# A change to a kernel

A Trainium2 kernel in raw Bass. Each change is traced through the code before it is run; then its result is given, and at the end why.

## The inputs

From the reference program:

~~~python
kernel_name = 'mk_early_fusion_embed_d2_tok_img768_r4_225593'
~~~

The reference program's inputs, by name, type and shape:

~~~text
x: float32 [32, 3, 64, 64]
x_txt: int32 [32, 32]
L0_tok_gamma: float32 [3840]
L0_tok_beta: float32 [3840]
L0_tok_W1: float32 [3840, 384]
L0_tok_b1: float32 [384]
L0_tok_W2: float32 [384, 192]
L0_tok_b2: float32 [192]
L0_txt_basin_coords: float32 [32000, 64]
L0_txt_proj_w: float32 [192, 64]
L0_txt_norm_w: float32 [192]
L0_attn_qkv_w: float32 [576, 192]
L0_attn_qkv_b: float32 [576]
L0_attn_proj_w: float32 [192, 192]
L0_attn_proj_b: float32 [192]
L0_attn_scale: float32 []
L0_attn_riem_scale: float32 []
L0_attn_grass_scale: float32 []
L0_attn_conv_w: float32 [12, 36]
L0_attn_conv_b: float32 [12]
L0_attn_bn_gamma: float32 [12]
L0_attn_bn_beta: float32 [12]
L0_attn_bn_mean: float32 [12]
L0_attn_bn_var: float32 [12]
L0_ffn_f_know: float32 [128, 192, 128]
L0_ffn_r_know: float32 [128, 128, 192]
L0_ffn_W_fk: float32 [192, 64]
L0_ffn_b_fk: float32 [64]
L0_ffn_W_rk: float32 [192, 64]
L0_ffn_b_rk: float32 [64]
L0_ffn_emb_fk: float32 [128, 64]
L0_ffn_emb_rk: float32 [128, 64]
L1_attn_proj_w: float32 [192, 192]
L1_attn_proj_b: float32 [192]
L1_ffn_phi: float32 [192, 64, 1]
L1_ffn_scale: float32 [1]
L1_ffn_w1: float32 [64, 192, 768]
L1_ffn_b1: float32 [64, 768]
L1_ffn_w2: float32 [64, 768, 192]
L1_ffn_b2: float32 [64, 192]
~~~

## The kernel

This version passes the check below. Parts that the changes do not touch are left out, as marked.

~~~python
from contextlib import ExitStack
import numpy as np
import concourse.bass as bass
from concourse import mybir
F32 = mybir.dt.float32
I32 = mybir.dt.int32
U32 = mybir.dt.uint32
ALU = mybir.AluOpType
ACT = mybir.ActivationFunctionType
X = mybir.AxisListType.X
B = 32
SEQ = 48
PATCHES, TEXT = 16, 32
TOK = B * SEQ
D = 192
HALF = 96
PAIR = 2 * SEQ
PAIRS = B // 2
HEADS, HD = 12, 16
HEADS_2 = HEADS // 2
GROUPS, GH = 4, 3
HID = 384
RING = 15
KCH = 30
LN_EPS = 1e-5
VOCAB, BASIN = 32000, 64
RCH = SEQ // 8
NEUR = 128
RANK = 128
TOPK = 4
FT = TOK // 128
SLOT = 64
BLOCKS = 224
EPT = 4
assert BLOCKS >= TOPK * TOK // SLOT + NEUR - 1
SLOTS, SHID = 64, 768
HCH = SHID // 128
class Steps:
    def __init__(self, eng, sem, base=0, turn=None, per=0):
        self.eng, self.sem, self.n, self.base, self.turn, self.per = eng, sem, 0, base, turn, per
    def value(self, n):
        return self.base + n if self.turn is None else self.turn * self.per + (self.base + n)
    def then(self, ins):
        self.mark(ins)
        self.eng.wait_ge(self.sem, self.value(self.n))
    def mark(self, ins):
        ins.then_inc(self.sem, 1)
        self.n += 1
    def wait(self):
        self.eng.wait_ge(self.sem, self.value(self.n))
def embed(nc, t, h_tok, gathered):
    with ExitStack() as ctx:
        def sb(name, shape, dt=F32):
            return ctx.enter_context(nc.sbuf_tensor(name, shape, dt))
        def pb(name, shape, dt=F32):
            return ctx.enter_context(nc.psum_tensor(name, shape, dt))
        phase = Phase(nc, ctx)
        sem = phase.sem
        quad = sb("quad", [128, 10, 4, 3, B])
        side = sb("side", [128, 8, 5, 3, B])
        sqr = sb("sqr", [128, 8, 4, 3, B])
# ... lines 62 to 67 stand in the diff
        st = [sb(f"st{i}", [128, 2, 16, B]) for i in range(4)]
        g1c1 = sb("g1c1", [128, 3, 2])
        b1 = sb("b1", [128, 3])
        w2 = sb("w2", [128, 3, D])
# ... lines 72 to 75 left out
        eps = sb("eps", [128, 2])
        ids = sb("ids", [128, 8], I32)
        idf = sb("idf", [128, 2, 8])
        idc = sb("idc", [128, 8], I32)
        rows = sb("rows", [128, 8, BASIN])
        rowsT = sb("rowsT", [BASIN, 2, 512])
        projT = sb("projT", [BASIN, D])
        normw = sb("normw", [128, D])
        txt = sb("txt", [128, 8, D])
# ... lines 85 to 96 stand in the diff
            "clamped", "txT", "txT_sb", "tx_ps", "tx_ss", "tx_std", "tx_sb"))
        tx_free = sem("tx_free")
        def patches(k):
            s, c, qy = k // 6, k // 2 % 3, k % 2
            if s < 3:
                y0 = 1 + qy + (0, -1, 1)[s]
                return quad[:, y0:y0 + 7:2, :, c, :]
            x0 = s - 3
            return side[:, qy:qy + 7:2, x0:x0 + 4, c, :]
        scope = ctx.enter_context(ExitStack())
# ... lines 107 to 129 stand in the diff
            nc.gpsimd.memset(eps[:, 1:2], 1e-8)
            nc.gpsimd.memset(ident[:], 0.0).then_inc(consts, 1)
            pool.wait_ge(consts, 1)
            nc.gpsimd.affine_select(out=half1[:, 0, :], in_=half1[:, 0, :], compare_op=ALU.is_ge, fill=0.0, base=63,
                                    pattern=[[0, 128]], channel_multiplier=-1)
            nc.gpsimd.affine_select(out=half1[:, 1, :], in_=half1[:, 1, :], compare_op=ALU.is_ge, fill=0.0, base=-64,
                                    pattern=[[0, 128]], channel_multiplier=1)
            nc.gpsimd.affine_select(out=ident[:], in_=ident[:], compare_op=ALU.not_equal, fill=1.0, base=0,
                                    pattern=[[-1, 128]], channel_multiplier=1).then_inc(consts, 1)
            pool.wait_ge(clamped, 1)
            for i in range(8):
                nc.gpsimd.indirect_dma_start(rows[:, i, :], None, t["basin"],
                                             bass.IndirectOffsetOnAxis(idc[:, i:i + 1], 0)).then_inc(gathered[i // 4], 16)
# ... lines 143 to 157 stand in the diff
                    for n in range(2):
                        src = psS[2 * side_ + n][:].rearrange("p (y x b) -> p y x b", y=4, x=4)
# ... lines 160 to 170 stand in the diff
                                     bias=g1c1[:, m, 1:2]).then_inc(acted, 1)
        @block.tensor
        def _(pe):
            pe.wait_ge(consts, 2)
            for stat in range(2):
# ... lines 176 to 178 left out
                for side_ in range(2):
                    for n in range(2):
# ... lines 181 to 199 stand in the diff
                    pe.wait_ge(sums_free, 2)
                else:
                    pe.wait_ge(txT_sb, g)
# ... lines 203 to 205 left out
                for i in range(4):
                    n = 4 * g + i
                    if i == 0:
                        pe.wait_ge(txT_sb, g + 1)
                    if n >= 3:
# ... lines 211 to 216 stand in the diff
                for m in range(3):
                    last = nc.tensor.matmul(psS[gh][:, 0:D], hid[:, m, 128 * gh:128 * gh + 128], w2[:, m, :],
                                            start=(m == 0), stop=(m == 2))
                last.then_inc(img_ps, 1)
# ... lines 221 to 226 stand in the diff
            ch.then(nc.vector.tensor_tensor(idf[:, 0, :], idf[:, 0, :], idf[:, 1, :], ALU.add))
            nc.vector.tensor_scalar(idc[:], idf[:, 0, :], 0.0, float(VOCAB - 1), ALU.max,
                                    ALU.min).then_inc(clamped, 1)
            v.wait_ge(x_in, 48)
            nc.vector.tensor_reduce(csum[:, 0], quad[:, 1:9].rearrange("p y x c b -> p (y x) b c"), X,
                                    ALU.add).then_inc(sums_in, 1)
# ... lines 233 to 244 stand in the diff
            def grid(a, stat):
                return a[:, stat].rearrange("p (y x) b -> p y x b", y=4)
            def add(dst, a, b):
# ... lines 248 to 263 left out
            for dy in (0, 1):
                for dx in (-1, 2):
                    add(s, of(s), at(dy, dx))
                    ch.wait()
            ch.then(nc.vector.scalar_tensor_tensor(out=s[:], in0=c0[:], scalar=3.0, in1=s[:], op0=ALU.mult,
                                                   op1=ALU.add))
            ch.then(nc.vector.tensor_tensor(c0[:, 0], s[:, 0], s[:, 0], ALU.mult))
# ... lines 271 to 292 stand in the diff
            v.wait_ge(main, KCH)
# ... lines 294 to 304 left out
class Phase:
    def __init__(self, nc, ctx):
        self.nc, self.ctx, self.sems = nc, ctx, []
    def sem(self, name):
        self.sems.append(self.ctx.enter_context(self.nc.semaphore(name)))
        return self.sems[-1]
# ... lines 311 to 313 left out
            def _(sp):
                for sem in self.sems:
                    sp.sem_clear(sem)
def spread(a, n):
    return a.unsqueeze(a.ndim).to_broadcast(list(a.shape) + [n])
# ... lines 319 to 327 left out
def prepare(nc, t, keep, h_tok, m_dram):
    with ExitStack() as ctx:
        def sb(name, shape, dt=F32):
            return ctx.enter_context(nc.sbuf_tensor(name, shape, dt))
        phase = Phase(nc, ctx)
        sem = phase.sem
# ... lines 334 to 337 left out
        xn = qk2[:, 2:4].rearrange("p a (r d) -> p (a r) d", d=D)
        stats = sb("stats", [HALF, 4, PAIRS])
        eps = sb("eps2", [HALF, 1])
# ... lines 341 to 343 left out
        NM = 2 * GH
# ... lines 345 to 347 left out
        w, w2 = sb("wv", [128, NM, HD]), sb("wv2", [128, NM])
# ... lines 349 to 354 left out
        h_in, w_in, c_in, dve, ln_sq, ln_std, eps_set = (sem(n) for n in (
            "h_in2", "w_in2", "c_in", "dve2", "ln_sq", "ln_std", "eps_set"))
        xn_ready, x_ps, x_sb, st_sb, f_ps, f_sb, q_ps, q_sb = (sem(n) for n in (
            "xn_ready", "x_ps", "x_sb", "st_sb", "f_ps", "f_sb", "q_ps", "q_sb"))
# ... lines 359 to 364 left out
        block = scope.enter_context(nc.Block())
        @block.gpsimd
        def _(pool):
            nc.gpsimd.memset(keep["Mbd"][:], 0.0)
            nc.gpsimd.memset(ones1[:], 1.0).then_inc(ones_set, 1)
        @block.sync
        def _(sp):
            sp.dma_start(h[:], h_tok.rearrange("(r b) s d -> (b s) r d", b=2)).then_inc(h_in, 16)
            for dst, src in ((wg, "wqk_groups"), (bg, "bqk_groups"), (ident, "ident")):
                sp.dma_start(dst[:], t[src]).then_inc(w_in, 16)
            for dst, src in ((wqk, "wqk"), (bqk, "bqk"), (headsum, "headsum"), (rowmask, "rowmask"), (wv_, "wv"), (bv, "bv")):
                sp.dma_start(dst[:], t[src]).then_inc(c_in, 16)
            sp.wait_ge(m_ready, 1)
            sp.dma_start(m_dram, M[:]).then_inc(m_out, 16)
            sp.wait_ge(m_out, 16)
# ... lines 380 to 492 left out
        def _(v):
# ... lines 494 to 510 left out
            for j in range(HD):
                L, C = SEQ - j, HD - 1 - j
# ... lines 513 to 570 left out
        def sb(name, shape, dt=F32):
            return ctx.enter_context(nc.sbuf_tensor(name, shape, dt))
        phase = Phase(nc, ctx)
        sem = phase.sem
        qkT, v_all, kn4, qn4c, Mbd, ident, oT = (keep[n] for n in ("qkT", "v_all", "kn4", "qn4c", "Mbd", "ident", "oT"))
        mask6 = sb("mask6", [HALF, HEADS_2])
        mix, mixr, scl, bncol = sb("mix", [128, 3, HALF]), sb("mixr", [128, 2, HALF]), sb("scl", [128, 3]), sb("bncol", [HALF, 5])
        inv, bias, eps = sb("inv", [HALF, 2]), sb("bias", [HALF, 1]), sb("eps4", [128, 2])
# ... lines 579 to 585 left out
        aq, sq, wq = (sb(n, [128, 2, RCH * SEQ]) for n in ("aq", "sq4", "wq"))
# ... lines 587 to 589 left out
        psS = ctx.enter_context(nc.psum_tensor("psSc", [128, 2, 2, 512], F32))
# ... lines 591 to 601 left out
        block = scope.enter_context(nc.Block())
# ... lines 603 to 607 left out
        def _(sp):
            for dst, src in ((mask6, "mask6"), (mix, "mix"), (bncol, "bncol")):
                sp.dma_start(dst[:], t[src]).then_inc(q["c_in4"], 16)
            for dst, src in ((mixr, "bnrow"), (scl, "scales")):
                sp.dma_start(dst[:], t[src].partition_broadcast(128)).then_inc(q["c_in4"], 16)
            for half in range(2):
                for h in range(HEADS_2):
                    g, m = divmod(HEADS_2 * half + h, GH)
                    sp.dma_start(Mbd[HD * h:HD * h + HD, half, :, HD * h:HD * h + HD],
                                 m_dram[B * g:B * g + B, m].rearrange("b a c -> a b c")).then_inc(q["m_in"], 16)
            sp.wait_ge(q["zeros"], 1)
            for dram in to_clear:
                rows = dram.rearrange("(p r) d -> p (r d)", p=128)
                for n in range(0, rows.shape[1], CLEAR):
                    sp.dma_start(rows[:, n:n + CLEAR], zeros[:]).then_inc(q["cleared"], 16)
            sp.wait_ge(q["cleared"], 16 * sum(dram.shape[0] * dram.shape[1] // (128 * CLEAR) for dram in to_clear))
# ... lines 624 to 902 left out
def route(nc, t, keep, xn_dram):
    with ExitStack() as ctx:
        def sb(name, shape, dt=F32):
            return ctx.enter_context(nc.sbuf_tensor(name, shape, dt))
# ... lines 907 to 913 stand in the diff
        emb, emb2, est = sb("emb", [128, 2, 64]), sb("emb2", [128, 2, 64]), sb("est", [128, 3, 2])
        embT, fT = sb("embT", [128, 128]), sb("fT", [128, TOK])
        upper, iota = sb("upper", [128, 128]), sb("iota", [128, BLOCKS])
        L, prod = sb("L", [128, FT, 2, NEUR]), sb("prod5", [128, FT, 2, NEUR])
        O = [sb(f"O{k}", [128, FT, 2, NEUR]) for k in range(TOPK)]
        cum = sb("cum", [128, FT, 2 * NEUR])
        red, vals, idx, idf = (sb("red", [128, 2, 2 * FT]), sb("vals", [128, 2 * FT, 8]),
                               sb("idx", [128, 2 * FT, 8], U32), sb("idf5", [128, 2 * FT, TOPK]))
        posf = sb("posf", [128, 2 * FT, TOPK])
        cnt, cnti, nbf = sb("cnt", [128, 2]), sb("cnti", [128, 2, 2], I32), sb("nbf", [128, 2])
        nbw, start, endc = sb("nbw", [128, 2, NEUR]), sb("start", [128, 2 * NEUR]), sb("endc", [128, 2])
# ... lines 925 to 931 stand in the diff
        scope = ctx.enter_context(ExitStack())
# ... lines 933 to 939 stand in the diff
            sp.dma_start(xn_dram.rearrange("(r p) d -> p r d", p=PAIR), sq[:]).then_inc(q["xn_out"], 16)
            sp.wait_ge(q["xn_out"], 16)
            sp.dma_start(xr[:], xn_dram.rearrange("(t p) d -> p t d", p=128)).then_inc(q["xr_in"], 16)
            sp.wait_ge(q["xr_in"], 16)
        @block.tensor
        def _(pe):
            pe.wait_ge(q["c_in"], 7 * 16)
            pe.wait_ge(q["set_up"], 1)
            for g in range(8):
                if g >= 4:
                    pe.wait_ge(q["h_sb"], g - 3)
# ... lines 951 to 959 stand in the diff
            pe.wait_ge(q["xn"], 1)
# ... lines 961 to 987 left out
            nc.tensor.matmul(ps[4][:, 1:2], cum[:, FT - 1, NEUR:], ones[:, 0:1], start=True, stop=True).then_inc(q["c_ps"], 1)
# ... lines 989 to 993 left out
            nc.tensor.matmul(ps[6][:, 0:2], ident[:], nbf[:], start=False, stop=True).then_inc(q["en_ps"], 1)
# ... lines 995 to 1008 left out
        def _(act):
# ... lines 1010 to 1021 left out
            for n in range(3):
                act.wait_ge(q["f_ps"], n + 1)
                nc.scalar.activation(fT[:, 512 * n:512 * n + 512], ps[5 + n][:], ACT.Identity,
                                     bias=bf[:]).then_inc(q["f_sb"], 1)
            for g in range(6):
                act.wait_ge(q["l_ps"], g + 1)
                nc.scalar.activation(L[:, 4 * (g // 2):4 * (g // 2) + 4, g % 2, :],
# ... lines 1029 to 1034 stand in the diff
            ch = Steps(v, q["dve"])
            ch.then(op.memset(ones[:], 1.0))
            op.memset(eps[:], LN_EPS).then_inc(q["set_up"], 1)
            v.wait_ge(q["c_in"], 7 * 16)
            ch.then(op.tensor_tensor(emb2[:], emb[:], emb[:], ALU.mult))
            op.tensor_reduce(est[:, 0], emb2[:], X, ALU.add).then_inc(q["e_sq"], 1)
            v.wait_ge(q["e_std"], 1)
# ... lines 1042 to 1047 stand in the diff
                op.tensor_tensor(hh, hh, ps[g % 4][0:HALF, 0:2 * D].rearrange("p (r d) -> p r d", r=2),
                                 ALU.add).then_inc(q["h_sb"], 1)
            v.wait_ge(q["h_sb"], 8)
            centred(nc, ch, q["ln_sq"], q["ln_std"], h[:], xc[:], sq[:], stats)
            op.tensor_tensor(sq[:], xc[:], spread(stats[:, 3], D), ALU.mult).then_inc(q["xn"], 1)
            v.wait_ge(q["l_sb"], 6)
            rows = L[:].rearrange("p t f e -> p (t f) e")
            prod3 = prod[:].rearrange("p t f e -> p (t f) e")
# ... lines 1056 to 1069 stand in the diff
            ch.then(op.tensor_scalar(red[:, 0], red[:, 0], 1e-8, None, ALU.add))
# ... lines 1071 to 1082 stand in the diff
            for i in range(1, FT):
                ch.then(op.tensor_tensor(cum[:, i, :], cum[:, i - 1, :], by_tile[:, i], ALU.add))
            op.memset(red[:, 0, 0:1], 0.0).then_inc(q["cums"], 1)
            v.wait_ge(q["c_ps"], 1)
# ... lines 1087 to 1090 left out
            op.tensor_copy(nbw[:], spread(nbf[:], NEUR)).then_inc(q["nb"], 1)
# ... lines 1092 to 1097 left out
            last.then_inc(q["gts"], 1)
            for i in range(FT):
# ... lines 1100 to 1116 stand in the diff
    PPT = 2 * PPG
    BPP = 2 * BPT
    TURNS = BLOCKS // (PPT * BPP)
    assert BLOCKS % (PPT * BPP) == 0
    with ExitStack() as ctx:
        def sb(name, shape, dt=F32):
            return ctx.enter_context(nc.sbuf_tensor(f"{name}_b{bank}", shape, dt))
        rows_in, pos, w4, eid, ident = (keep[n] for n in ("rows_in", "pos", "w4", "eid", "ident"))
        xb = [sb(f"xb{g}", [TILE, GRP, w_in]) for g in range(2)]
        yb = [sb(f"yb{g}", [TILE, GRP, w_out]) for g in range(2)]
# ... lines 1127 to 1137 stand in the diff
        scope = ctx.enter_context(ExitStack())
        block = scope.enter_context(nc.Block())
        @block.gpsimd
        def _(pool):
            for i in range(FT):
                for k in range(TOPK):
                    nc.gpsimd.indirect_dma_start(slots_in, bass.IndirectOffsetOnAxis(pos[:, 2 * i + bank, k:k + 1], 0),
                                                 rows_in[:, i, 0:w_in], None).then_inc(scat, 16)
            for g in range(2):
                pool.wait_ge(st[g], 16 * TURNS)
            for k in range(TOPK):
                for i in range(FT):
                    nc.gpsimd.indirect_dma_start(got[:, i, k, :], None, slots_out,
                                                 bass.IndirectOffsetOnAxis(pos[:, 2 * i + bank, k:k + 1], 0)).then_inc(gath[k], 16)
        def load_w(eng, turn, p, part):
            for u in range(p * BPP + part * BPT, p * BPP + (part + 1) * BPT):
                e = eng.value_load(eid[0:1, bass.ds(turn * (PPT * BPP) + (u + bank * BLOCKS), 1)])
                eng.dma_start(wb[u][:], weights[bass.ds(e, 1)].rearrange("e (c p) n -> p (e c) n", p=HW)).then_inc(w_ld[p], 16)
        @block.sync
        def _(sp):
# ... lines 1158 to 1163 stand in the diff
            for g in range(2):
                load_x(0, g)
            with sp.Fori(0, TURNS - 1) as i:
                for p in range(PPT):
                    if p % PPG == PPG - 1:
                        sp.wait_ge(t_ps, i * PPT + (p + 1))
                        load_x(i + 1, p // PPG)
                    sp.wait_ge(y_ps, i * PPT + (p + 1))
                    load_w(sp, i + 1, p, 0)
        @block.tensor
        def _(pe):
# ... lines 1175 to 1235 left out
        def _(v):
            def turn(i, first=False):
                for p in range(PPT):
                    v.wait_ge(y_ps, i * PPT + (p + 1))
                    if p % PPG == 0 and not first:
                        v.wait_ge(st[p // PPG], i * 16)
                    b0 = 2 * (p % PPG)
                    nc.vector.tensor_copy(yb[p // PPG][:, b0:b0 + 2, :].rearrange("p j n -> p (j n)"),
                                          psO[p][:, 0:2 * w_out]).then_inc(y_sb, 1)
            turn(0, first=True)
            with v.Fori(0, TURNS - 1) as i:
                turn(i + 1)
            for k in range(TOPK):
# ... lines 1249 to 1255 stand in the diff
                        nc.vector.scalar_tensor_tensor(out=out, in0=got[:, i, k, :], scalar=w, in1=out, op0=ALU.mult,
                                                       op1=ALU.add).then_inc(acc, 1)
        scope.close()
        phase.clear()
def slots(nc, t, keep, ffn_dram, y_dram, out):
    with ExitStack() as ctx:
        def sb(name, shape, dt=F32):
            return ctx.enter_context(nc.sbuf_tensor(name + "_s", shape, dt))
# ... lines 1264 to 1270 stand in the diff
        C, cred = sb("C", [HALF, PAIRS, SLOTS]), sb("cred", [HALF, 2, PAIRS])
# ... lines 1272 to 1276 left out
        w1 = [sb(f"w1{u}", [HALF, EPT * 2, SHID]) for u in range(2)]
        w2 = [sb(f"w2{u}", [128, EPT * HCH, D]) for u in range(2)]
        b1, b2 = sb("b1", [128, SLOTS, HCH]), sb("b2", [128, D])
        hrow, hT = sb("hrow", [128, 2, HALF * 4]), sb("hT", [128, HCH, EPT, B])
        yall = sb("yall", [128, SLOTS // EPT, D])
# ... lines 1282 to 1288 stand in the diff
        w1_ld, w2_ld = ([phase.sem(f"sl_w{n}{u}") for u in range(2)] for n in (1, 2))
# ... lines 1290 to 1292 left out
        block = scope.enter_context(nc.Block())
        def bank(i, rows, cols):
            return ps[i][0:rows, 0:cols]
        @block.sync
        def _(sp):
            sp.dma_start(sq[:], ffn_dram.rearrange("(r p) d -> p r d", p=PAIR)).then_inc(q["h_in"], 16)
            for dst, src in ((phi, "phi"), (own, "own"), (b1, "slot_b1")):
# ... lines 1300 to 1307 stand in the diff
                sp.dma_start(w2[u][:], t["slot_w2"][bass.ds(n, EPT)].rearrange("e (c p) n -> p (e c) n", p=128)).then_inc(w2_ld[u], 16)
# ... lines 1309 to 1331 left out
        def _(pool):
            def stage(j, u):
                nc.gpsimd.tensor_copy(xst[u][:], xsT[:, :, bass.ds(j * EPT, EPT), :]).then_inc(q["xst"], 1)
            pool.wait_ge(q["xs_sb"], 8)
            stage(0, 0)
            stage(1, 1)
            with pool.Fori(0, TURNS // 2 - 1) as i:
                for u in range(2):
                    pool.wait_ge(q["h_ps"], i * 2 + (u + 1))
                    stage(i * 2 + (u + 2), u)
# ... lines 1342 to 1440 left out
        def _(act):
            act.wait_ge(q["set_up"], 1)
            act.wait_ge(q["p_ps"], 1)
# ... lines 1444 to 1451 stand in the diff
                nc.scalar.activation(xT[:, half, 384 * r:384 * r + 384], bank(g % 4, HALF, 384), ACT.Copy).then_inc(q["x_sb"], 1)
            flat = dT[:].rearrange("p b m -> p (b m)")
            for n in range(3):
                act.wait_ge(q["lt_ps"], n + 1)
# ... lines 1456 to 1477 left out
        def _(v):
            op = nc.vector
# ... lines 1480 to 1494 stand in the diff
            op.scalar_tensor_tensor(out=phi[:], in0=phi[:], scalar=scl[:, 0:1],
# ... lines 1496 to 1503 stand in the diff
            op.tensor_tensor(dT[:], dT[:], spread(dred[:, 0], SEQ), ALU.subtract).then_inc(q["d_sub"], 1)
            v.wait_ge(q["ln_sb"], 2)
            ch.then(op.tensor_reduce(cred[:, 0], C[:], X, ALU.max))
            op.tensor_tensor(C[:], C[:], spread(cred[:, 0], SLOTS), ALU.subtract).then_inc(q["c_sub"], 1)
# ... lines 1508 to 1559 left out
def build(nc, t):
    def dram(name, *shape):
        return nc.dram_tensor(name, shape, F32).ap()
    h_tok, m_dram, xn_dram = dram("h_tok", B, SEQ, D), dram("m_dram", 128, GH, HD, HD), dram("xn_dram", TOK, D)
    x_slots, f_slots = dram("x_slots", BLOCKS * SLOT, D), dram("f_slots", BLOCKS * SLOT, RANK)
    g_slots, r_slots = dram("g_slots", BLOCKS * SLOT, RANK), dram("r_slots", BLOCKS * SLOT, D)
    ffn_dram, y_dram = dram("ffn_dram", TOK, D), dram("y_dram", SLOTS, B, D)
    with ExitStack() as ctx:
        gathered = [ctx.enter_context(nc.semaphore(f"gathered{g}")) for g in range(2)]
        scat = [ctx.enter_context(nc.semaphore(f"scattered{bank}")) for bank in range(2)]
        gath = [[ctx.enter_context(nc.semaphore(f"routed_in{bank}_{k}")) for k in range(TOPK)] for bank in range(2)]
        embed(nc, t, h_tok, gathered)
        def hold(scope, *tensors):
            for name, shape, dt in tensors:
                keep[name] = scope.enter_context(nc.sbuf_tensor("keep_" + name, shape, dt))
        keep = {}
        hold(ctx, ("h", [HALF, PAIRS, D], F32), ("ident", [128, 128], F32), ("xT", [HALF, 2, TOK], F32))
        with ExitStack() as outer:
# ... lines 1578 to 1584 left out
            with ExitStack() as scope:
                hold(scope, ("pos", [128, 2 * FT, TOPK], I32), ("w4", [128, 2 * FT, TOPK], F32), ("eid", [1, 2 * BLOCKS], I32),
# ... lines 1587 to 1596 stand in the diff
                        sp.dma_start(ffn_dram.rearrange("(t p) d -> p t d", p=128), ffn[:]).then_inc(ffn_out, 16)
                        sp.wait_ge(ffn_out, 16)
        slots(nc, t, keep, ffn_dram, y_dram, t["out"])
def lay_out(a):
    x = a["x"].reshape(B, 3, 8, 8, 4, 2, 8)
    w1 = a["L0_tok_W1"].reshape(5, 3, 2, 8, 2, 8, HID)
    gb = np.stack([a["L0_tok_gamma"], a["L0_tok_beta"]], -1).reshape(5, 3, 2, 8, 2, 8, 2)
    def features(w):
        w = np.concatenate([w[:3], w[3:, :, :, :, ::-1]])
        return w.transpose(4, 3, 5, 0, 1, 2, 6).reshape(128, KCH, -1)
    out = {
# ... lines 1608 to 1613 stand in the diff
        "text_ids": a["x_txt"].reshape(8, 128).T,
# ... lines 1615 to 1635 left out
    out |= {
# ... lines 1637 to 1640 left out
        "bv": a["L0_attn_qkv_b"][2 * D:].reshape(1, D),
        "mix": mix.reshape(128, 3, HALF),
# ... lines 1643 to 1649 stand in the diff
        "upper": np.triu(np.ones((128, 128), np.float32), 1),
        "iota": np.tile(np.arange(BLOCKS, dtype=np.float32), (128, 1)),
# ... lines 1652 to 1675 left out
~~~

## The check

Each version is built for the chip and then run in the instruction-level simulator with its race detector on. The run must end, and the outputs must be finite and agree with the reference within bounds. A version can fail by a data race, a semaphore race, a deadlock, NaN or inf, wrong values, a read of memory that it has not written, or a refusal by the build. The simulator fills memory that was never written with NaN and refuses most reads of bytes that still belong to an earlier tile.

## Change 1, to the kernel above

~~~diff
--- before.py
+++ after.py
@@ -62,6 +62,7 @@
         w1 = sb("w1", [128, KCH, HID])
         w1g = sb("w1g", [128, RING, HID])
         gb = sb("gb", [128, KCH, 2])
+        gsum, gsel = sb("gsum", [128, HID]), sb("gsel", [128, 2])
         csum = sb("csum", [128, 2, 32, B])
         half1 = sb("half1", [128, 2, 128])
         qstat = sb("qstat", [128, 2, 10, 10, B])
@@ -85,12 +86,14 @@
         txsq = sb("txsq", [128, D])
         rms = sb("rms", [128, 3, 8])
         psH = [pb(f"psH{m}", [128, 512]) for m in range(3)]
-        psC = pb("psC", [128, 3, 2])
+        psP = pb("psP", [128, 512])
+        psC = psP[:, HID:HID + 6].rearrange("p (m s) -> p m s", m=3)
         psS = [pb(f"psS{i}", [128, 512]) for i in range(4)]
         x_in, w1_in, s_in, id_in = sem("x_in"), [sem(f"w1_in{i}") for i in range(3)], sem("s_in"), sem("id_in")
         pads, consts = sem("pads"), sem("consts")
         squared, sums_in, sums_out, sums_free = sem("squared"), sem("sums_in"), sem("sums_out"), sem("sums_free")
         dve, scaled, small, main = sem("dve"), sem("scaled"), sem("small"), sem("main")
+        zeroed, parts, parts_sb = sem("zeroed"), sem("parts"), sem("parts_sb")
         var_in, std_out = sem("var_in"), sem("std_out")
         pre_act, acted, img_ps, img_sb, stored = sem("pre_act"), sem("acted"), sem("img_ps"), sem("img_sb"), sem("stored")
         clamped, txT, txT_sb, tx_ps, tx_ss, tx_std, tx_sb = (sem(n) for n in (
@@ -107,23 +110,24 @@
         block = scope.enter_context(nc.Block())
         @block.sync
         def _(sp):
-            sp.wait_ge(pads, 1)
             sp.dma_start(quad[:, 1:9], t["x_quads"]).then_inc(x_in, 16)
             for i in range(3):
                 sp.dma_start(w1[:, 10 * i:10 * i + 10], t["W1"][:, 10 * i:10 * i + 10]).then_inc(w1_in[i], 16)
+            sp.wait_ge(tx_sb, 8)
+            for q in range(4):
+                sp.dma_start(h_tok[:, PATCHES:SEQ].rearrange("(i b) s d -> b s i d", b=4)[q],
+                             txt[32 * q:32 * q + 32]).then_inc(stored, 16)
             sp.wait_ge(img_sb, 4)
             for gw in range(4):
                 sp.dma_start(h_tok[:, 0:PATCHES].rearrange("b (gh gw) d -> gw b gh d", gw=4)[gw],
                              img[32 * gw:32 * gw + 32]).then_inc(stored, 16)
-            sp.wait_ge(tx_sb, 8)
-            for q in range(4):
-                sp.dma_start(h_tok[:, PATCHES:SEQ].rearrange("(i b) s d -> b s i d", b=4)[q],
-                             txt[32 * q:32 * q + 32]).then_inc(stored, 16)
             sp.wait_ge(stored, 8 * 16)
         @block.gpsimd
         def _(pool):
-            nc.gpsimd.memset(quad[:], 0.0)
-            nc.gpsimd.memset(side[:], 0.0)
+            for y in (0, 9):
+                nc.gpsimd.memset(quad[:, y], 0.0)
+            nc.gpsimd.memset(side[0:64, :, 4], 0.0)
+            nc.gpsimd.memset(side[64:128, :, 0], 0.0)
             nc.gpsimd.memset(qstat[:], 0.0).then_inc(pads, 1)
             nc.gpsimd.memset(half1[:], 1.0)
             nc.gpsimd.memset(eps[:, 0:1], LN_EPS)
@@ -143,15 +147,15 @@
         @block.scalar
         def _(act):
             act.dma_start(ids[:], t["text_ids"]).then_inc(id_in, 16)
-            act.wait_ge(pads, 1)
             act.dma_start(side[0:64, :, 0:4], t["x_quads"][0:64]).then_inc(x_in, 16)
             act.dma_start(side[64:128, :, 1:5], t["x_quads"][64:128]).then_inc(x_in, 16)
-            for dst, src in ((gb, "gb"), (b1, "b1"), (w2, "W2"), (projT, "txt_projT")):
+            for dst, src in ((gb, "gb"), (b1, "b1"), (w2, "W2"), (projT, "txt_projT"), (gsel, "gsel")):
                 act.dma_start(dst[:], t[src]).then_inc(s_in, 16)
             for dst, src in ((b2, "b2"), (normw, "txt_norm")):
                 act.dma_start(dst[:], t[src].partition_broadcast(128)).then_inc(s_in, 16)
             act.wait_ge(x_in, 48)
             nc.scalar.activation(sqr[:], quad[:, 1:9], ACT.Square).then_inc(squared, 1)
+            act.wait_ge(pads, 1)
             for stat in range(2):
                 act.wait_ge(sums_out, stat + 1)
                 for side_ in range(2):
@@ -160,11 +164,11 @@
                         dst = qstat[:, stat, 1 + 4 * n:5 + 4 * n, 1 + side_:8 + side_:2, :]
                         last = nc.scalar.activation(dst, src, ACT.Copy, scale=1.0 / (5 * 768))
                 last.then_inc(sums_free, 1)
-            act.wait_ge(var_in, 1)
-            nc.scalar.activation(st[3][:, 1], st[3][:, 0], ACT.Sqrt, bias=eps[:, 0:1]).then_inc(std_out, 1)
             act.wait_ge(tx_ss, 1)
             nc.scalar.activation(rms[:, 1, :], rms[:, 0, :], ACT.Sqrt, bias=eps[:, 1:2],
                                  scale=1.0 / D).then_inc(tx_std, 1)
+            act.wait_ge(var_in, 1)
+            nc.scalar.activation(st[3][:, 1], st[3][:, 0], ACT.Sqrt, bias=eps[:, 0:1]).then_inc(std_out, 1)
             for m in range(3):
                 act.wait_ge(pre_act, m + 1)
                 nc.scalar.activation(hid[:, m, :], hid[:, m, :], ACT.Gelu,
@@ -181,19 +185,15 @@
                         last = nc.tensor.matmul(psS[2 * side_ + n][:], half1[:, side_, :],
                                                 csum[:, stat, 16 * n:16 * n + 16, :], start=True, stop=True)
                 last.then_inc(sums_out, 1)
-            pe.wait_ge(s_in, 6 * 16)
-            for m in range(3):
-                for k in range(KCH):
+            pe.wait_ge(s_in, 7 * 16)
+            pe.wait_ge(zeroed, 1)
+            for k in range(KCH):
+                if k % 10 == 0:
                     pe.wait_ge(w1_in[k // 10], 16)
-                    last = nc.tensor.matmul(psC[:, m, :], w1[:, k, 128 * m:128 * m + 128], gb[:, k, :],
-                                            start=(k == 0), stop=(k == KCH - 1))
-            last.then_inc(small, 1)
-            for k in range(KCH):
-                pe.wait_ge(scaled, k + 1)
-                for m in range(3):
-                    last = nc.tensor.matmul(psH[m][:], w1g[:, k % RING, 128 * m:128 * m + 128], patches(k),
-                                            start=(k == 0), stop=(k == KCH - 1))
-                last.then_inc(main, 1)
+                g = k % 4
+                last = nc.tensor.matmul(psP[32 * g:32 * g + 2, 0:HID], gb[:, k, :], w1[:, k, :], start=(k < 4),
+                                        stop=(k >= KCH - 4))
+            last.then_inc(parts, 1)
             for g in range(2):
                 pe.wait_ge(gathered[g], 4 * 16)
                 if g == 0:
@@ -211,6 +211,16 @@
                         pe.wait_ge(tx_free, n - 2)
                     nc.tensor.matmul(psS[1 + n % 3][:, 0:D], rowsT[:, g, 128 * i:128 * i + 128], projT[:],
                                      start=True, stop=True).then_inc(tx_ps, 1)
+            pe.wait_ge(parts_sb, 1)
+            for m in range(3):
+                last = nc.tensor.matmul(psC[:, m, :], gsum[:, 128 * m:128 * m + 128], gsel[:], start=True, stop=True)
+            last.then_inc(small, 1)
+            for k in range(KCH):
+                pe.wait_ge(scaled, k + 1)
+                for m in range(3):
+                    last = nc.tensor.matmul(psH[m][:], w1g[:, k % RING, 128 * m:128 * m + 128], patches(k),
+                                            start=(k == 0), stop=(k == KCH - 1))
+                last.then_inc(main, 1)
             pe.wait_ge(acted, 3)
             pe.wait_ge(tx_free, 8)
             for gh in range(4):
@@ -221,6 +231,7 @@
         @block.vector
         def _(v):
             ch = Steps(v, dve)
+            nc.vector.memset(psP[:], 0.0).then_inc(zeroed, 1)
             v.wait_ge(id_in, 16)
             ch.then(nc.vector.tensor_copy(idf[:, 0, :], ids[:]))
             ch.then(nc.vector.tensor_scalar(idf[:, 1, :], idf[:, 0, :], 0.0, float(VOCAB), ALU.is_lt, ALU.mult))
@@ -233,12 +244,27 @@
             v.wait_ge(squared, 1)
             nc.vector.tensor_reduce(csum[:, 1], sqr[:].rearrange("p y x c b -> p (y x) b c"), X,
                                     ALU.add).then_inc(sums_in, 1)
-            v.wait_ge(s_in, 6 * 16)
-            for k in range(KCH):
+            v.wait_ge(s_in, 7 * 16)
+            def by_gamma(k):
                 v.wait_ge(w1_in[k // 10], 16)
                 if k >= RING:
                     v.wait_ge(main, k - RING + 1)
                 nc.vector.tensor_scalar(w1g[:, k % RING, :], w1[:, k, :], gb[:, k, 0:1], None, ALU.mult).then_inc(scaled, 1)
+            for k in range(RING):
+                by_gamma(k)
+            v.wait_ge(parts, 1)
+            nc.vector.tensor_copy(gsum[:], psP[:, 0:HID]).then_inc(parts_sb, 1)
+            for g in range(2):
+                v.wait_ge(txT, g + 1)
+                nc.vector.tensor_copy(rowsT[:, g, :], psS[0][0:BASIN, :]).then_inc(txT_sb, 1)
+                for i in range(4):
+                    n = 4 * g + i
+                    v.wait_ge(tx_ps, n + 1)
+                    nc.vector.tensor_copy(txt[:, n, :], psS[1 + n % 3][:, 0:D]).then_inc(tx_free, 1)
+                    v.wait_ge(tx_free, n + 1)
+                    ch.then(nc.vector.tensor_tensor_reduce(txsq[:], txt[:, n, :], txt[:, n, :], 1.0, 0.0, ALU.mult,
+                                                           ALU.add, rms[:, 0, n:n + 1]))
+            nc.vector.memset(rms[:, 2, 0:1], 0.0).then_inc(tx_ss, 1)
             v.wait_ge(sums_free, 2)
             def q(stat, y, x):
                 return qstat[:, stat, 1 + y:8 + y:2, 1 + x:8 + x:2, :]
@@ -271,22 +297,13 @@
             nc.vector.tensor_tensor(u[:, 0], s[:, 1], c0[:, 0], ALU.subtract).then_inc(var_in, 1)
             v.wait_ge(std_out, 1)
             ch.then(nc.vector.reciprocal(c1[:, 0], u[:, 1]))
-            for g in range(2):
-                v.wait_ge(txT, g + 1)
-                nc.vector.tensor_copy(rowsT[:, g, :], psS[0][0:BASIN, :]).then_inc(txT_sb, 1)
-                for i in range(4):
-                    n = 4 * g + i
-                    v.wait_ge(tx_ps, n + 1)
-                    nc.vector.tensor_copy(txt[:, n, :], psS[1 + n % 3][:, 0:D]).then_inc(tx_free, 1)
-                    v.wait_ge(tx_free, n + 1)
-                    ch.then(nc.vector.tensor_tensor_reduce(txsq[:], txt[:, n, :], txt[:, n, :], 1.0, 0.0, ALU.mult,
-                                                           ALU.add, rms[:, 0, n:n + 1]))
-            nc.vector.memset(rms[:, 2, 0:1], 0.0).then_inc(tx_ss, 1)
             v.wait_ge(tx_std, 1)
             ch.then(nc.vector.reciprocal(rms[:, 2, :], rms[:, 1, :]))
             for n in range(8):
                 nc.vector.scalar_tensor_tensor(out=txt[:, n, :], in0=txt[:, n, :], scalar=rms[:, 2, n:n + 1],
                                                in1=normw[:], op0=ALU.mult, op1=ALU.mult).then_inc(tx_sb, 1)
+            for k in range(RING, KCH):
+                by_gamma(k)
             v.wait_ge(small, 1)
             ch.then(nc.vector.tensor_scalar(g1c1[:, :, 0], psC[:, :, 0], -1.0, None, ALU.mult))
             ch.then(nc.vector.tensor_tensor(g1c1[:, :, 1], psC[:, :, 1], b1[:], ALU.add))
@@ -907,7 +924,7 @@
         h, xT, oT, ident = keep["h"], keep["xT"], keep["oT"], keep["ident"]
         pos, w4, eid, xr = keep["pos"], keep["w4"], keep["eid"], keep["rows_in"]
         xc, sq, stats = sb("xc5", [HALF, PAIRS, D]), sb("sq5", [HALF, PAIRS, D]), sb("stats5", [HALF, 4, PAIRS])
-        projT, projb = sb("projT5", [HALF, 2, D]), sb("projb5", [1, D])
+        projT, projb = sb("projT5", [HALF, 2, D]), sb("projb5", [HALF, D])
         ones = sb("ones5", [128, 128])
         eps = sb("eps5", [128, 1])
         Wf, bf = sb("Wf", [HALF, 2, 128]), sb("bf", [128, 1])
@@ -925,7 +942,7 @@
         gt, ef = sb("gt", [128, 2, BLOCKS]), sb("ef", [1, 2 * BLOCKS])
         ps = [ctx.enter_context(nc.psum_tensor(f"psr{i}", [128, 512], F32)) for i in range(8)]
         names = ("c_in dve set_up o_ps h_sb ln_sq ln_std xn xn_out xr_in x_ps x_sb e_sq e_std e_n e_ps e_sb f_ps f_sb "
-                 "l_ps l_sb l_sub l_exp chosen cums r_ps r_sb c_ps nb st_ps en_ps gts b_ps st_sb").split()
+                 "l_ps l_sb l_sub l_exp hot hot_sum placed cums r_ps r_sb c_ps nb st_ps en_ps gts b_ps st_sb").split()
         phase = Phase(nc, ctx)
         q = {n: phase.sem("rt_" + n) for n in names}
         LBANK = [0, 3, 1, 5, 2, 6]
@@ -933,7 +950,8 @@
         block = scope.enter_context(nc.Block())
         @block.sync
         def _(sp):
-            for dst, src in ((projT, "attn_projT"), (projb, "attn_projb"), (Wf, "Wf"), (bf, "bf"), (emb, "emb"),
+            sp.dma_start(projb[:], t["attn_projb"].partition_broadcast(HALF)).then_inc(q["c_in"], 16)
+            for dst, src in ((projT, "attn_projT"), (Wf, "Wf"), (bf, "bf"), (emb, "emb"),
                              (upper, "upper"), (iota, "iota")):
                 sp.dma_start(dst[:], t[src]).then_inc(q["c_in"], 16)
             sp.wait_ge(q["xn"], 1)
@@ -951,9 +969,8 @@
                 for j in range(2):
                     out = ps[g % 4][0:HALF, D * j:D * j + D]
                     for half in range(2):
-                        nc.tensor.matmul(out, oT[:, half, PAIR * (2 * g + j):PAIR * (2 * g + j + 1)], projT[:, half, :],
-                                         start=(half == 0), stop=False)
-                    last = nc.tensor.matmul(out, ones[0:1, 0:HALF], projb[:], start=False, stop=True)
+                        last = nc.tensor.matmul(out, oT[:, half, PAIR * (2 * g + j):PAIR * (2 * g + j + 1)],
+                                                projT[:, half, :], start=(half == 0), stop=(half == 1))
                 last.then_inc(q["o_ps"], 1)
             pe.wait_ge(q["e_n"], 1)
             nc.tensor.transpose(ps[4][:, 0:128], emb2[:].rearrange("p f d -> p (f d)"), ident[:]).then_inc(q["e_ps"], 1)
@@ -1029,6 +1046,13 @@
                                      ps[LBANK[g]][:].rearrange("p (t e) -> p t e", t=4), ACT.Copy).then_inc(q["l_sb"], 1)
             act.wait_ge(q["l_sub"], 1)
             nc.scalar.activation(L[:], L[:], ACT.Exp).then_inc(q["l_exp"], 1)
+        places = cum[:].rearrange("p t (f e) -> p t f e", f=2)
+        @block.gpsimd
+        def _(pool):
+            pool.wait_ge(q["hot"], 2)
+            nc.gpsimd.tensor_tensor(prod[:], O[0][:], O[1][:], ALU.add).then_inc(q["hot_sum"], 1)
+            pool.wait_ge(q["r_sb"], FT)
+            nc.gpsimd.tensor_tensor(O[3][:], O[3][:], places, ALU.mult).then_inc(q["placed"], 1)
         @block.vector
         def _(v):
             op = nc.vector
@@ -1042,6 +1066,7 @@
             ch.then(op.tensor_scalar(est[:, 1], est[:, 1], 1e-8, None, ALU.add))
             ch.then(op.reciprocal(est[:, 2], est[:, 1]))
             op.tensor_tensor(emb2[:], emb[:], spread(est[:, 2], 64), ALU.mult).then_inc(q["e_n"], 1)
+            ch.then(op.tensor_tensor(h[:], h[:], projb[:].unsqueeze(1).to_broadcast([HALF, PAIRS, D]), ALU.add))
             for g in range(8):
                 v.wait_ge(q["o_ps"], g + 1)
                 hh = h[:, 2 * g:2 * g + 2, :]
@@ -1056,14 +1081,14 @@
             ch.then(op.tensor_reduce(red[:, 0], rows, X, ALU.max))
             op.tensor_tensor(rows, rows, spread(red[:, 0], NEUR), ALU.subtract).then_inc(q["l_sub"], 1)
             v.wait_ge(q["l_exp"], 1)
-            ch.then(op.tensor_reduce(red[:, 0], rows, X, ALU.add))
-            ch.then(op.reciprocal(red[:, 1], red[:, 0]))
-            ch.then(op.tensor_tensor(rows, rows, spread(red[:, 1], NEUR), ALU.mult))
+            ch.mark(op.tensor_reduce(red[:, 0], rows, X, ALU.add))
             for r in range(2 * FT):
                 ch.mark(op.max(vals[:, r, :], rows[:, r, :]))
             ch.wait()
             for r in range(2 * FT):
                 ch.mark(op.max_index(idx[:, r, :], vals[:, r, :], rows[:, r, :]))
+            ch.then(op.reciprocal(red[:, 1], red[:, 0]))
+            ch.then(op.tensor_tensor(vals[:, :, 0:TOPK], vals[:, :, 0:TOPK], spread(red[:, 1], TOPK), ALU.mult))
             ch.mark(op.tensor_reduce(red[:, 0], vals[:, :, 0:TOPK], X, ALU.add))
             ch.wait()
             ch.mark(op.tensor_copy(idf[:], idx[:, :, 0:TOPK]))
@@ -1071,12 +1096,12 @@
             ch.then(op.reciprocal(red[:, 1], red[:, 0]))
             ch.mark(op.tensor_tensor(w4[:], vals[:, :, 0:TOPK], spread(red[:, 1], TOPK), ALU.mult))
             for k in range(TOPK):
-                ch.mark(op.tensor_tensor(O[k][:].rearrange("p t f e -> p (t f) e"),
-                                         iota[:, 0:NEUR].unsqueeze(1).to_broadcast([128, 2 * FT, NEUR]),
-                                         spread(idf[:, :, k], NEUR), ALU.is_equal))
-            ch.wait()
-            ch.mark(op.tensor_tensor(L[:], O[0][:], O[1][:], ALU.add))
-            ch.then(op.tensor_tensor(prod[:], O[2][:], O[3][:], ALU.add))
+                op.tensor_tensor(O[k][:].rearrange("p t f e -> p (t f) e"),
+                                 iota[:, 0:NEUR].unsqueeze(1).to_broadcast([128, 2 * FT, NEUR]),
+                                 spread(idf[:, :, k], NEUR), ALU.is_equal).then_inc(q["hot"], 1)
+            v.wait_ge(q["hot"], TOPK)
+            ch.then(op.tensor_tensor(L[:], O[2][:], O[3][:], ALU.add))
+            v.wait_ge(q["hot_sum"], 1)
             ch.then(op.tensor_tensor(L[:], L[:], prod[:], ALU.add))
             by_tile = L[:].rearrange("p t f e -> p t (f e)")
             ch.then(op.tensor_copy(cum[:, 0, :], by_tile[:, 0]))
@@ -1100,17 +1125,18 @@
                 v.wait_ge(q["r_ps"], min(i + 2, FT))
                 op.tensor_tensor(cum[:, i, :], ps[i % 4][:, 0:256], start[:], ALU.add).then_inc(q["r_sb"], 1)
             v.wait_ge(q["r_sb"], FT)
-            places = cum[:].rearrange("p t (f e) -> p t f e", f=2)
-            for k in range(TOPK):
+            for k in range(TOPK - 1):
                 ch.then(op.tensor_tensor(prod[:], O[k][:], places, ALU.mult))
                 ch.then(op.tensor_reduce(posf[:, :, k], prod3, X, ALU.add))
+            v.wait_ge(q["placed"], 1)
+            ch.then(op.tensor_reduce(posf[:, :, 3], O[3][:].rearrange("p t f e -> p (t f) e"), X, ALU.add))
             ch.mark(op.tensor_copy(pos[:], posf[:]))
             v.wait_ge(q["b_ps"], 1)
             ch.then(op.tensor_scalar(ef[:], ps[7][0:1, 0:2 * BLOCKS], float(NEUR - 1), None, ALU.min))
             ch.then(op.tensor_copy(eid[:], ef[:]))
         scope.close()
         phase.clear()
-def routed(nc, t, keep, bank, scat, gath, w_in, w_out, slots_in, slots_out, weights, out_rows):
+def routed(nc, t, keep, bank, scat, gath, w_in, w_out, slots_in, slots_out, weights, out_rows, bias):
     HW = min(w_in, HALF) if w_in == D else w_in
     PARTS = w_in // HW
     TILE, BPT, GRP, PPG = 128, 128 // SLOT, 4, 2
@@ -1127,11 +1153,13 @@
         wb = [sb(f"wb{u}", [HW, PARTS, w_out]) for u in range(PPT * BPP)]
         xT = [sb(f"xbT{p}", [HW, 2, PARTS, TILE]) for p in range(PPT)]
         got = sb("got", [128, FT, TOPK, w_out])
+        biasr = sb("biasr", [128, w_out]) if bias is not None else None
         psT = [ctx.enter_context(nc.psum_tensor(f"psT{bank}_{p}", [128, 512], F32)) for p in range(PPT)]
         psO = [ctx.enter_context(nc.psum_tensor(f"psO{bank}_{p}", [128, 512], F32)) for p in range(PPT)]
         phase = Phase(nc, ctx)
         def sem(n):
             return phase.sem(f"rd{bank}_{n}")
+        bias_in = sem("bias_in")
         x_ld, st = ([sem(f"{n}{g}") for g in range(2)] for n in ("x_ld", "st"))
         w_ld = [sem(f"w_ld{p}") for p in range(PPT)]
         t_ps, t_sb, y_ps, y_sb, acc = (sem(n) for n in ("t_ps", "t_sb", "y_ps", "y_sb", "acc"))
@@ -1158,6 +1186,9 @@
             def load_x(turn, g):
                 sp.dma_start(xb[g][:], slots_in[bass.ds((turn * 2 + g) * (GRP * TILE), GRP * TILE), :].rearrange(
                     "(j p) d -> p j d", p=TILE)).then_inc(x_ld[g], 16)
+            if bias is not None:
+                sp.dma_start(biasr[:], bias.partition_broadcast(128)).then_inc(bias_in, 16)
+                sp.wait_ge(bias_in, 16)
             for p in range(PPT):
                 load_w(sp, 0, p, 0)
             sp.wait_ge(scat, 16 * FT * TOPK)
@@ -1249,7 +1280,10 @@
                 v.wait_ge(gath[k], 16 * FT)
                 for i in range(FT):
                     out, w = out_rows[:, i, :], w4[:, 2 * i + bank, k:k + 1]
-                    if k == 0:
+                    if k == 0 and bias is not None:
+                        nc.vector.scalar_tensor_tensor(out=out, in0=got[:, i, k, :], scalar=w, in1=biasr[:], op0=ALU.mult,
+                                                       op1=ALU.add).then_inc(acc, 1)
+                    elif k == 0:
                         nc.vector.tensor_scalar(out, got[:, i, k, :], w, None, ALU.mult).then_inc(acc, 1)
                     else:
                         v.wait_ge(acc, (k - 1) * FT + i + 1)
@@ -1264,7 +1298,7 @@
         h, xT, ident = keep["h"], keep["xT"], keep["ident"]
         xn, sq = (sb(n, [HALF, PAIRS, D]) for n in ("xn", "sq"))
         stats, l2 = sb("stats", [HALF, 4, PAIRS]), sb("l2", [HALF, 3, PAIRS])
-        projb, eps = sb("projb", [HALF, D]), sb("eps", [HALF, 1])
+        eps = sb("eps", [HALF, 1])
         ones = sb("ones", [HALF, HALF])
         phi, phi2, scl, pn = sb("phi", [HALF, 2, SLOTS]), sb("phi2", [HALF, 2, SLOTS]), sb("scl", [HALF, 1]), sb("pn", [HALF, 2, SLOTS])
         dT, dred = sb("dT", [SLOTS, B, SEQ]), sb("dred", [SLOTS, 2, B])
@@ -1282,7 +1316,7 @@
         ys = w2[0][:, 0:PAIRS, :]
         ps = [ctx.enter_context(nc.psum_tensor(f"pss{i}", [128, 512], F32)) for i in range(8)]
         phase = Phase(nc, ctx)
-        names = ("h_in c_in set_up dve ln_sq ln_std l2_sq l2_std xn x_ps x_sb p_sq p_ps p_std phin lt_ps lt_sb ln_ps "
+        names = ("h_in c_in set_up dve ln_sq ln_std l2_std xn x_ps x_sb p_sq p_ps p_std phin lt_ps lt_sb ln_ps "
                  "ln_sb d_sub d_exp c_sub c_exp d_nrm dt_ps d_sb c_nrm ct_ps ct_sb xs_ps xs_sb xst h_ps h_sb ht_ps h_pre h_act y_ps y_sb "
                  "y_st ys_in ys_sb f_ps f_sb stored").split()
         q = {n: phase.sem("sl_" + n) for n in names}
@@ -1300,8 +1334,7 @@
                 sp.dma_start(dst[:], t[src]).then_inc(q["c_in"], 16)
             for bb in range(2):
                 sp.dma_start(b2[SLOTS * bb:SLOTS * bb + SLOTS, :], t["slot_b2"]).then_inc(q["c_in"], 16)
-            for dst, src in ((projb, "second_projb"), (scl, "phi_scale")):
-                sp.dma_start(dst[:], t[src].partition_broadcast(HALF)).then_inc(q["c_in"], 16)
+            sp.dma_start(scl[:], t["phi_scale"].partition_broadcast(HALF)).then_inc(q["c_in"], 16)
             def load_first(n, u):
                 sp.dma_start(w1[u][:], t["slot_w1"][bass.ds(n, EPT)].rearrange("e (c p) n -> p (e c) n", p=HALF)).then_inc(w1_ld[u], 16)
             def load_second(n, u):
@@ -1444,8 +1477,7 @@
             nc.scalar.activation(pn[:, 0, :], bank(4, HALF, SLOTS), ACT.Sqrt).then_inc(q["p_std"], 1)
             act.wait_ge(q["ln_sq"], 1)
             nc.scalar.activation(stats[:, 2], stats[:, 1], ACT.Sqrt, bias=eps[:], scale=1.0 / D).then_inc(q["ln_std"], 1)
-            act.wait_ge(q["l2_sq"], 1)
-            nc.scalar.activation(l2[:, 1], l2[:, 0], ACT.Sqrt).then_inc(q["l2_std"], 1)
+            nc.scalar.activation(l2[:, 1], stats[:, 1], ACT.Sqrt).then_inc(q["l2_std"], 1)
             for g in range(8):
                 half, r = g % 2, g // 2
                 act.wait_ge(q["x_ps"], g + 1)
@@ -1480,15 +1512,11 @@
             ch = Steps(v, q["dve"])
             ch.mark(op.memset(ones[:], 1.0))
             op.memset(eps[:], LN_EPS).then_inc(q["set_up"], 1)
-            v.wait_ge(q["c_in"], 7 * 16)
+            v.wait_ge(q["c_in"], 6 * 16)
             op.tensor_tensor(phi2[:], phi[:], phi[:], ALU.mult).then_inc(q["p_sq"], 1)
             v.wait_ge(q["h_in"], 16)
             ch.then(op.tensor_tensor(h[:], h[:], sq[:], ALU.add))
-            ch.then(op.tensor_tensor(h[:], h[:], projb[:].unsqueeze(1).to_broadcast([HALF, PAIRS, D]), ALU.add))
             centred(nc, ch, q["ln_sq"], q["ln_std"], h[:], xn[:], sq[:], stats)
-            ch.then(op.tensor_tensor(xn[:], xn[:], spread(stats[:, 3], D), ALU.mult))
-            ch.then(op.tensor_tensor(sq[:], xn[:], xn[:], ALU.mult))
-            op.tensor_reduce(l2[:, 0], sq[:], X, ALU.add).then_inc(q["l2_sq"], 1)
             v.wait_ge(q["p_std"], 1)
             ch.then(op.tensor_scalar(pn[:, 0, :], pn[:, 0, :], 1e-12, None, ALU.max))
             ch.then(op.reciprocal(pn[:, 1, :], pn[:, 0, :]))
@@ -1496,8 +1524,10 @@
                                     in1=pn[:, 1, :].unsqueeze(1).to_broadcast([HALF, 2, SLOTS]), op0=ALU.mult,
                                     op1=ALU.mult).then_inc(q["phin"], 1)
             v.wait_ge(q["l2_std"], 1)
+            ch.then(op.tensor_tensor(l2[:, 1], l2[:, 1], stats[:, 3], ALU.mult))
             ch.then(op.tensor_scalar(l2[:, 1], l2[:, 1], 1e-12, None, ALU.max))
             ch.then(op.reciprocal(l2[:, 2], l2[:, 1]))
+            ch.then(op.tensor_tensor(l2[:, 2], l2[:, 2], stats[:, 3], ALU.mult))
             op.tensor_tensor(xn[:], xn[:], spread(l2[:, 2], D), ALU.mult).then_inc(q["xn"], 1)
             v.wait_ge(q["lt_sb"], 3)
             ch.then(op.tensor_reduce(dred[:, 0], dT[:], X, ALU.max))
@@ -1587,10 +1617,10 @@
                      ("rows_in", [128, FT, D], F32))
                 route(nc, t, keep, xn_dram)
                 hf = scope.enter_context(nc.sbuf_tensor("hf", [128, FT, RANK], F32))
-                routed(nc, t, keep, 0, scat[0], gath[0], D, RANK, x_slots, f_slots, t["f_know"], hf)
+                routed(nc, t, keep, 0, scat[0], gath[0], D, RANK, x_slots, f_slots, t["f_know"], hf, None)
                 keep["rows_in"] = hf
                 ffn = scope.enter_context(nc.sbuf_tensor("ffn", [128, FT, D], F32))
-                routed(nc, t, keep, 1, scat[1], gath[1], RANK, D, g_slots, r_slots, t["r_know"], ffn)
+                routed(nc, t, keep, 1, scat[1], gath[1], RANK, D, g_slots, r_slots, t["r_know"], ffn, t["second_projb"])
                 with nc.semaphore("ffn_out") as ffn_out, nc.Block() as block:
                     @block.sync
                     def _(sp):
@@ -1608,6 +1638,7 @@
         "x_quads": x.transpose(5, 3, 6, 2, 4, 1, 0).reshape(128, 8, 4, 3, B),
         "W1": features(w1),
         "gb": features(gb),
+        "gsel": (np.arange(128)[:, None] % 32 == np.arange(2)).astype(np.float32),
         "b1": a["L0_tok_b1"].reshape(3, 128).T,
         "W2": a["L0_tok_W2"].reshape(3, 128, D).transpose(1, 0, 2),
         "b2": a["L0_tok_b2"],
@@ -1643,7 +1674,7 @@
         "bncol": np.tile(np.stack(bn, -1), (8, 1)),
         "bnrow": np.tile(np.stack([a["L0_attn_bn_gamma"], a["L0_attn_bn_var"]]), (1, 8)),
         "attn_projT": a["L0_attn_proj_w"].T.reshape(2, HALF, D).transpose(1, 0, 2),
-        "attn_projb": a["L0_attn_proj_b"].reshape(1, D),
+        "attn_projb": a["L0_attn_proj_b"],
         "Wf": np.concatenate([a["L0_ffn_W_fk"], a["L0_ffn_W_rk"]], 1).reshape(2, HALF, 128).transpose(1, 0, 2),
         "bf": np.concatenate([a["L0_ffn_b_fk"], a["L0_ffn_b_rk"]]).reshape(128, 1),
         "emb": np.stack([a["L0_ffn_emb_fk"], a["L0_ffn_emb_rk"]], 1),
~~~

### Trace

1. The hunks, in order.
- embed buffers: adds `gsum`, `gsel`; `psC` becomes columns 384..389 of a new full bank `psP`; semaphores `zeroed`, `parts`, `parts_sb`.
- sync: drops the `pads` wait; text stores go before image stores.
- gpsimd: memsets only the borders of `quad` and `side`.
- scalar: `pads` wait moves after Square; `s_in` counts 7 loads; text Sqrt precedes variance Sqrt.
- tensor: partial sums into `psP[32g:32g+2]`; the `psC` and `psH` matmuls move after the text section.
- vector: memset of `psP`; `by_gamma` split at RING; copy to `gsum`; text section moved earlier.
- route: `projb` broadcast to 96 rows and added on vector; `hot`, `hot_sum`, `placed`; a gpsimd block; softmax scale applied to `vals` only.
- routed: optional `biasr`, `bias_in`.
- slots: `projb` and `l2_sq` removed; `c_in` 6*16; l2 norm derived from `stats`.
- build and lay_out: bias argument, `gsel`, flat `attn_projb`.

2. Border memsets. Do they overlap the loads? The DMAs write `quad[:, 1:9]`, `side[0:64, :, 0:4]`, `side[64:128, :, 1:5]`. The memsets write rows 0 and 9, `side[0:64, :, 4]`, `side[64:128, :, 0]`. The sets are disjoint and together cover both tensors. The borders are read through `patches(k)`: s=1, qy=0 starts at row 0; s=2, qy=1 reads rows 3..9. The tensor engine starts with `pe.wait_ge(consts, 2)`, and `consts` is raised by gpsimd instructions after those memsets. `qstat` is written on scalar behind `act.wait_ge(pads, 1)`.

3. `s_in`: five loads plus `b2` and `normw` give 7*16, the value both waiters use.

4. Partial sums in `psP`. k=0..3 have `start=True` at partitions 0, 32, 64, 96. k=4 adds at g=0; k=26..29 stop g=2,3,0,1. The Trainium skill, PSUM — Partial Sum Buffer, says a first matmul clears bits for its bank and only the quadrants it writes, so the four groups are independent. It warns against different row tiles in one bank; these contract over all 128 rows and differ by column tile. Trainium skill, TensorE: Matmul & The Clock Gate, lists 96 as a legal column position matching the output's start partition. The other partitions hold the memset's zeros, ordered by `pe.wait_ge(zeroed, 1)`.

5. `gsel[p, s]` is 1 where p%32 equals s, so `psC[:, m, s]` sums the four partials of statistic s: the old quantity. Is the shared bank contested? The vector copy follows `parts`; the `psC` matmuls follow `parts_sb`; `psC` is read after `small`. Banks: 3+1+4 = 8.

6. Deadlock in embed? Vector runs `by_gamma(0..14)` without `main`, then the text section, which the tensor engine now reaches before `psH`. At n=3 tensor needs `tx_free` 1, given at vector's n=0; g=1 needs `txT_sb` 1. Then k=15 needs `main` 1, which needs `scaled` 1 and `parts_sb`; k=29 needs `main` 15. Scalar order `tx_ss`, `var_in` matches vector's. Image matmuls into `psS` keep `pe.wait_ge(tx_free, 8)`. No cycle forms.

7. route, `projb`. `c_in` is still 1+6 = 7 loads. The add to `h` is behind `c_in` and ends in `ch.then`. Dividing by a positive row sum does not change the top indices.

8. route, the `dve` chain. `max_index` ×24 are marked, `ch.then(reciprocal)` waits for all marks, so scaling `vals` follows those reads. The reduce into `red[:, 0]` follows the reciprocal's completion. `tensor_copy(idf...)` is marked; the `+1e-8` and reciprocal `then` calls cover it before the `O[k]` writes.

9. The removed `ch.wait()` covered the `w4` mark, which reads `vals` and `red[:, 1]`. The next `ch.then` (L = O2+O3) waits for the full count including that mark. That write of `L` follows the reads of `rows`, waited in step 8. `O[2]`, `O[3]` are covered by `hot` 4.

10. Gpsimd in route. `hot` 2: only vector instructions raise it, and the scalar, vector and gpsimd queues are strict FIFO per the third skill page used, Advanced Engine Details being silent on more; correcting that attribution, the FIFO statement stands in the PSUM page already cited. So value 2 means `O[0]`, `O[1]`. Is `prod` touched earlier? Only `prod3` is defined in the printed lines. Vector reads it after `hot_sum`, and overwrites it later. The second instruction waits `r_sb` 12, writes `O[3]` after vector's read (completed before any `r_sb`), reads `cum` beside vector's reads; vector reads `O[3]` after `placed`. All operands are SBUF fp32. Gpsimd wrote `prod`, not `O[3]`, before. `ch.mark(tensor_copy(pos, posf))` follows a `then`.

11. routed bias. Vector reads `biasr` at k=0 with no wait on `bias_in`. Is it ordered? Sync waits `bias_in` 16 before issuing `load_w` and `load_x`. Those loads raise `w_ld` and `x_ld`; vector's `turn` waits `y_ps` from the matmuls consuming them. The tensor block, lines 1175 to 1235, is left out. The chain closes through `sp.wait_ge(bias_in, 16)`. `biasr` is [128, 192] for bank 1, matching `out`. The bias enters once, at k=0.

12. slots `c_in`: 3 + 2 + 1 = 6 loads, matching vector. The old count was 7. Does another engine wait on `c_in`? In route the tensor block opens with `pe.wait_ge(q["c_in"], 7 * 16)`. The slots tensor block lies in lines 1342 to 1440, left out; no hunk touches it. The printed lines show no surviving 7*16 there.

13. slots l2. The new Sqrt reads `stats[:, 1]` behind `ln_sq`, as its neighbour does with `scale=1.0 / D`, so it holds the sum of squares of centred rows. Norm = sqrt(sum)·rstd; the final factor rstd/norm is applied to centred `xn`, the same product. The body of `centred` is left out, so a later write to `stats[:, 1]` is not visible. The removed `ch.then` on `xn` was the first reader of `stats[:, 3]`; now `ch.then` calls on `pn` come before the new read. `phin` is unchanged. `l2[:, 1]` is written on scalar and read after `l2_std`. Whether tensor waited on `l2_sq` is unseen; the name is gone from the list with its only printed users.

14. Weighing. No printed line yields a certain fault. The riskiest new accesses are the four groups in `psP`, closed by `zeroed`, `parts`, `parts_sb`, and the read of `biasr`, closed by `sp.wait_ge(bias_in, 16)`. Residual risks rank: the builder's handling of outputs at partition 96, a race report on the border memsets or `hot` 2, an unseen `c_in` count. The forecast is a pass.

Verdict before the run: it passes the check (chance of passing: 66 in 100).

### Result

The version failed with a data race.

~~~text
RaceCondition: Serialization hazard (Pool instruction with Q7 core 4 writing SBUF partitions 64-79 then Pool instruction with Q7 core 0 writing SBUF partitions 64-79): the earlier instruction is Pool instruction #6 and engine Pool is only synchronized with Pool instructions through #4 when the current instruction issues; two Q7 cores both reading, or both writing, the same 16 SBUF partitions at the same time can corrupt data and hang the Pool engine (seen on trn2 hardware). Make the Pool engine wait for the earlier instruction's completion before it issues the current one.
Earlier instruction:
I-70 :  PL Memset out=[dt.float32@quad_set+3456:[[3840, 128], [1, 384]]] mode=Const constant=0 
Current instruction:
I-72 :  PL Memset out=[dt.float32@side_set+245760:[[3840, 64], [480, 8], [1, 96]]] mode=Const constant=0 
~~~

## Trying a fix

The message names a serialization hazard on the Pool engine. I-70 is `nc.gpsimd.memset(quad[:, y], 0.0)` at y=9: offset 9·384 = 3456, all 128 partitions, Pool instruction #6. I-72 is `nc.gpsimd.memset(side[64:128, :, 0], 0.0)`: offset 64·3840 = 245760. Cores are counted from the operand's start partition, so core 4 writes partitions 64-79 in I-70 and core 0 writes them in I-72. Pool is synchronized only through #4. The change's half-height memset set this off; the following `qstat` memset meets it again, with core 4 after core 0. A repair must order both neighbours or take this write off Pool. The vector engine has no such cores, so moving it cures both pairs; tensor then needs its completion. The other printed Pool compute operands show no second offset start.

~~~diff
--- before.py
+++ after.py
@@ -128,5 +128,4 @@
                 nc.gpsimd.memset(quad[:, y], 0.0)
             nc.gpsimd.memset(side[0:64, :, 4], 0.0)
-            nc.gpsimd.memset(side[64:128, :, 0], 0.0)
             nc.gpsimd.memset(qstat[:], 0.0).then_inc(pads, 1)
             nc.gpsimd.memset(half1[:], 1.0)
@@ -187,5 +186,5 @@
                 last.then_inc(sums_out, 1)
             pe.wait_ge(s_in, 7 * 16)
-            pe.wait_ge(zeroed, 1)
+            pe.wait_ge(zeroed, 2)
             for k in range(KCH):
                 if k % 10 == 0:
@@ -232,4 +231,5 @@
         def _(v):
             ch = Steps(v, dve)
+            nc.vector.memset(side[64:128, :, 0], 0.0).then_inc(zeroed, 1)
             nc.vector.memset(psP[:], 0.0).then_inc(zeroed, 1)
             v.wait_ge(id_in, 16)
~~~

The border memsets left on Pool all start at partition 0, so each core keeps its own 16 partitions. `zeroed` now counts two vector instructions, and tensor waits for 2 before any partial sum and long before `patches(k)` reads `side`. The moved write stays disjoint from the scalar queue's loads, and neither memset waits on anything. The remaining risk is a fault that this early stop hid, in the new Pool block of route or behind an unseen `c_in` wait. Chance of passing: 74 in 100.

The patched version passed the check.

The pass confirms that starting every remaining border memset on Pool at partition 0 clears the hazard; the version was not run on a chip. It is a cure: that write leaves Pool. Tensor now waits for it before the partial sums, sooner than `patches(k)` needs; the count has to be 2, since the memset of `psP`, which the partial sums need, is the second to raise `zeroed`. "A repair must order both neighbours or take this write off Pool" is too narrow: a full-width memset from partition 0, with the load waiting, also serves. Its word "neighbours" is loose as well: I-71, the memset of `side[0:64, :, 4]`, stands between the reported pair and touches none of partitions 64-127, so the order that matters is against the `quad` memsets before it and the `qstat` memset after.

## Why change 1 failed

The deciding rule comes from the check's message: two Q7 cores writing the same 16 partitions at once is a hazard, whatever the bytes. The Trainium skill, GPSIMD Engine Reference, agrees that consecutive Pool instructions are no barrier between cores. Before the change the memsets of `quad` and `side` spanned all 128 partitions from 0, so one core kept each group. The message reports corruption and hangs on trn2 hardware; a chip was not run.

The trace in hindsight. Step 2 went wrong in what it left out. "The sets are disjoint and together cover both tensors" is true of bytes, but the step compared the memsets with the DMA loads and the tensor reads, and not with their neighbours on gpsimd. It did not ask which Q7 core writes which partitions.

Step 14 listed "a race report on the border memsets" as a residual risk, with no mechanism. Its sentence "No printed line yields a certain fault" is false: the printed memsets raise the reported hazard.

Step 10 used strict FIFO to read `hot` 2, which vector instructions raise, and that use holds. Issue order does not keep one Q7 core from starting its share of the next instruction while another core is still writing, and no step applied this to the border memsets. Step 10 also holds a garbled attribution to a page that added nothing. The counts in steps 3, 5, 7 and 12 recount correctly. The patched version passed with the rest of the change in place, so no second fault showed.

To carry over. When a change splits a full-width gpsimd write into pieces that start at a partition other than 0, work out which Q7 core serves each group of 16 partitions, counting from the operand's start. Where a different core writes the same group in any other gpsimd compute instruction, adjacent or not, look for a completion wait or an explicit drain between the two, even when the bytes are disjoint.
